# A change to a kernel

A Trainium2 kernel in Tile. Each change is traced through the code before it is run; then its result is given, and at the end why.

## The inputs

The reference program's inputs, by name, type and shape:

~~~text
L0_attn_a_x: float32 [8, 512, 128]
L0_attn_a_time_maa_x: float32 [128]
L0_attn_a_time_maa_w: float32 [128]
L0_attn_a_time_maa_k: float32 [128]
L0_attn_a_time_maa_v: float32 [128]
L0_attn_a_time_maa_r: float32 [128]
L0_attn_a_time_maa_g: float32 [128]
L0_attn_a_time_maa_w1: float32 [128, 160]
L0_attn_a_time_maa_w2: float32 [5, 32, 128]
L0_attn_a_time_decay: float32 [128]
L0_attn_a_time_decay_w1: float32 [128, 64]
L0_attn_a_time_decay_w2: float32 [64, 128]
L0_attn_a_time_faaaa: float32 [16, 8]
L0_attn_a_W_r: float32 [128, 128]
L0_attn_a_W_k: float32 [128, 128]
L0_attn_a_W_v: float32 [128, 128]
L0_attn_a_W_g: float32 [128, 128]
L0_attn_a_W_o: float32 [128, 128]
L0_attn_a_ln_gamma: float32 [128]
L0_attn_a_ln_beta: float32 [128]
L0_attn_b_Wq: float32 [128, 128]
L0_attn_b_Wk: float32 [128, 128]
L0_attn_b_Wv: float32 [128, 128]
L0_attn_b_Wo: float32 [128, 128]
L0_attn_b_Wqp: float32 [128, 128]
L0_attn_b_Wkp: float32 [128, 128]
L0_attn_b_lambda_raw: float32 [16]
L0_ffn_router_w: float32 [8, 128]
L0_ffn_w1: float32 [8, 256, 128]
L0_ffn_w2: float32 [8, 128, 256]
~~~

## The kernel

This version passes the check below.

~~~python
import math
from contextlib import ExitStack
import concourse.bass as bass
import concourse.tile as tile
from concourse import mybir
from concourse._compat import with_exitstack
FP = mybir.dt.float32
FR = mybir.dt.float32r
BF = mybir.dt.bfloat16
U32 = mybir.dt.uint32
AF = mybir.ActivationFunctionType
ALU = mybir.AluOpType
AX = mybir.AxisListType
PSUM = bass.MemoryType.PSUM
B, T, C = 8, 512, 128
H, K = 16, 8
NT = T // 128
E, F = 8, 256
LN_EPS = 1e-5
GN_EPS = 1e-5 * 8**2
AMP_EPS = 1e-6
SCALE = 1.0 / math.sqrt(K)
PI = 3.1415925
MASKED = -1e30
LOWEST = -3e38
ROUND = 2.0**23
TRIG, LOGS, GELU = "silu_and_others", "natural_log_exp_and_others", "gelu_and_others"
PAIR = 2
TILES = PAIR * T * 2 // 128 + E - 1
COLS = dict(ident=128, tie=64, mean=128, iota=TILES + 1, which=2, reset=E * PAIR * NT)
MIX_COLS = dict(sel=64, block=128, center=128, pmean=128)
BF_COLS = dict(mask=T, before=128, ones=128)
def columns(table):
    at, n = {}, 0
    for name, w in table.items():
        at[name] = slice(n, n + w)
        n += w
    return at, n
@with_exitstack
def hybrid_layer_kernel(
    ctx: ExitStack,
    tc: tile.TileContext,
    x: bass.AP,
    vecs: bass.AP,
    maa_w1: bass.AP,
    maa_w2: bass.AP,
    dec_w1: bass.AP,
    dec_w2: bass.AP,
    w_rkvgo: bass.AP,
    w_attn: bass.AP,
    w_ao: bass.AP,
    router: bass.AP,
    experts: bass.AP,
    consts: bass.AP,
    mix_consts: bass.AP,
    bf_consts: bass.AP,
    out: bass.AP,
    qk_dram: bass.AP,
    mv_dram: bass.AP,
    av_dram: bass.AP,
    xs0_dram: bass.AP,
    xs1_dram: bass.AP,
    ys0_dram: bass.AP,
    ys1_dram: bass.AP,
):
    nc = tc.nc
    xs_dram, ys_dram = (xs0_dram, xs1_dram), (ys0_dram, ys1_dram)
    V, G, A, PE, SP = nc.vector, nc.gpsimd, nc.scalar, nc.tensor, nc.sync
    cp = ctx.enter_context(tc.tile_pool(name="const", bufs=1))
    me = ctx.enter_context(tc.tile_pool(name="moe", bufs=1))
    at = ctx.enter_context(tc.tile_pool(name="feat", bufs=1))
    pe_ = ctx.enter_context(tc.tile_pool(name="pe", bufs=1, space=PSUM))
    pm_ = ctx.enter_context(tc.tile_pool(name="pm", bufs=2, space=PSUM))
    def const(name, shape, src=None, dtype=FP, eng=None, pool=None):
        t = (pool or cp).tile(shape, dtype, tag=name, name=name)
        if src is not None:
            (eng or SP).dma_start(t, src)
        return t
    def bank(name, pool=None, tag="e"):
        return (pool or pe_).tile([128, T], FP, tag=tag, name=name)
    xb = [cp.tile([128, NT, C], FP, tag=f"x{b}", name=f"x{b}") for b in range(B)]
    def load_x(b):
        SP.dma_start(xb[b], x[b].rearrange("(t p) c -> p t c", p=128))
    load_x(0)
    cols, n_cols = columns(COLS)
    cst = const("cst", [128, n_cols], consts, eng=A)
    ident, head_mean = cst[:, cols["ident"]], cst[:, cols["mean"]]
    vec = const("vec", [128, 11], vecs, eng=A)
    maa_x, maa_f, decay, u = vec[:, 0:1], vec[:, 1:6], vec[:, 6:7], vec[:, 7:8]
    gamma, beta, lam_c = vec[:, 8:9], vec[:, 9:10], vec[:, 10:11]
    rwt = const("rwt", [128, E], router)
    wv = const("wv", [128, C], w_attn[:, 4 * C : 5 * C])
    wao = const("wao", [128, C], w_ao)
    bcols, n_bcols = columns(BF_COLS)
    in_bf = const("in_bf", [128, n_bcols], dtype=BF)
    def filled(name, shape, value):
        t = const(name, shape)
        G.memset(t, value)
        return t
    neg_half = filled("neg_half", [128, NT], -0.5)
    euler = filled("euler", [128, PAIR * NT], math.e)
    ones = filled("ones", [128, 1], 1.0)
    amp_eps = filled("amp_eps", [128, 1], AMP_EPS)
    gn_eps = filled("gn_eps", [128, 1], GN_EPS)
    wah = const("wah", [128, 4 * C], dtype=FR)
    wal = const("wal", [128, 4 * C], dtype=FR)
    with tc.tile_pool(name="parts", bufs=1) as pp:
        wa = const("wa", [128, 4 * C], w_attn[:, 0 : 4 * C], pool=pp)
        V.tensor_copy(wah, wa)
        V.tensor_tensor(wal, wa, wah.bitcast(FP), ALU.subtract)
        fb = const("fb", [128, n_bcols], bf_consts, pool=pp)
        V.tensor_copy(in_bf, fb)
        zero = const("zero", [128, C], pool=pp)
        G.memset(zero, 0.0)
        for i in range(2):
            SP.dma_start(
                xs_dram[i].rearrange("(j p) c -> p j c", p=128), zero.unsqueeze(1).to_broadcast([128, TILES, C])
            )
    visit = dict(table=None, load=None, acts=[])
    def follows(ins, before):
        tc.add_manual_dep(
            ins, before.name,
            mybir.DependencyInfo(mybir.DependencyClass.NoSync, mybir.DependencyReason.DATA),
            reason="activation tables",
        )
    def act(table, *args, **kw):
        if table != visit["table"]:
            load = A.preload_act_table_set(table).ins
            for ins in [visit["load"]] * (visit["load"] is not None) + visit["acts"]:
                follows(load, ins)
            visit.update(table=table, load=load, acts=[])
        ins = A.activation(*args, **kw).ins
        follows(ins, visit["load"])
        visit["acts"].append(ins)
    act(GELU, lam_c, lam_c, AF.Tanh)
    G.tensor_scalar(lam_c, lam_c, -0.25, None, ALU.mult)
    G.tensor_scalar(gamma, gamma, -0.25, None, ALU.mult)
    G.tensor_scalar(beta, beta, 0.5, None, ALU.mult)
    def normalized(b, pool, tag="xn", bufs=1):
        def tile_(name, shape, bufs=1):
            return pool.tile([128, NT, *shape], FP, tag=tag + name, name=tag + name, bufs=bufs)
        st, mv, rs, xn = tile_("st", [6]), tile_("mv", [2]), tile_("rs", []), tile_("", [C], bufs)
        for t in range(NT):
            V.bn_stats(st[:, t, :], xb[b][:, t, :])
        for t in range(NT):
            V.bn_aggr(mv[:, t, :], st[:, t, :])
        G.tensor_scalar(rs, mv[:, :, 1], LN_EPS, None, ALU.add)
        G.tensor_tensor(rs, rs, neg_half, ALU.pow)
        for t in range(NT):
            V.tensor_scalar(
                xn[:, t, :], xb[b][:, t, :], mv[:, t, 0:1], rs[:, t : t + 1], ALU.subtract, ALU.mult
            )
        return xn
    def transposed(xn, p):
        for t in range(NT):
            PE.transpose(p[:, t * 128 : (t + 1) * 128], xn[:, t, :], ident)
        return p
    def product(p, wh, wl, xh, xl):
        PE.matmul(p, wh, xh, start=True, stop=False)
        PE.matmul(p, wh, xl, start=False, stop=False)
        PE.matmul(p, wl, xh, start=False, stop=True)
    def run(*lists):
        n = max(map(len, lists), default=0)
        done = [0] * len(lists)
        for i in range(n):
            for k, steps in enumerate(lists):
                while done[k] * n < (i + 1) * len(steps):
                    steps[done[k]]()
                    done[k] += 1
    def last_of_pool():
        return next(
            i for i in reversed(nc.cur_bb.bb.instructions)
            if i.engine == mybir.EngineType.Pool and "Tensor" in type(i).__name__
        )
    group_of = [0]
    def small(name, shape, dtype=FP, bufs=1):
        return me.tile([128, *shape], dtype, tag=f"{name}{len(shape)}", name=name, bufs=bufs)
    def selected(lg, TT):
        other = lg.unsqueeze(2).to_broadcast([128, TT, E, E])
        own = lg.unsqueeze(3).to_broadcast([128, TT, E, E])
        front = small("front", [PAIR * NT, E, E], BF)[:, 0:TT]
        level = small("level", [PAIR * NT, E, E], BF)[:, 0:TT]
        V.tensor_tensor(level, other, own, ALU.is_equal)
        V.tensor_tensor(front, other, own, ALU.is_gt)
        flat = level.rearrange("p t e f -> p t (e f)")
        G.tensor_tensor(flat, flat, cst[:, cols["tie"]].unsqueeze(1).to_broadcast([128, TT, E * E]), ALU.mult)
        G.tensor_tensor(front, front, level, ALU.add)
        ahead = small("ahead", [PAIR * NT, E])[:, 0:TT]
        V.tensor_reduce(ahead, front, AX.X, ALU.add)
        sel = small("sel", [2, PAIR * NT, E])[:, :, 0:TT]
        V.tensor_tensor(
            sel, ahead.unsqueeze(1).to_broadcast([128, 2, TT, E]),
            cst[:, cols["which"]].unsqueeze(2).unsqueeze(3).to_broadcast([128, 2, TT, E]), ALU.is_equal,
        )
        return sel
    def weights(lg, sel, TT):
        own = small("own", [2, PAIR * NT, E])[:, :, 0:TT]
        V.tensor_tensor(own, sel, lg.unsqueeze(1).to_broadcast([128, 2, TT, E]), ALU.mult)
        g = small("gate", [2, PAIR * NT], bufs=3)[:, :, 0:TT]
        V.tensor_reduce(g, own, AX.X, ALU.add)
        d = small("d", [PAIR * NT])[:, 0:TT]
        V.tensor_tensor(d, g[:, 1], g[:, 0], ALU.subtract)
        G.tensor_tensor(d, euler[:, 0:TT], d, ALU.pow)
        V.tensor_scalar(g[:, 0], d, 1.0, None, ALU.add)
        V.reciprocal(g[:, 0], g[:, 0])
        V.tensor_tensor(g[:, 1], d, g[:, 0], ALU.mult)
        return g
    def moe(bs, last):
        turn = group_of[0] % 2
        group_of[0] += 1
        xs, ys = xs_dram[turn], ys_dram[turn]
        TT = NT * len(bs)
        n_tiles = TT * 2 + E - 1
        w = {"xn": []}
        lg = small("lg", [PAIR * NT, E], bufs=2)[:, 0:TT]
        def norm(k):
            xn = normalized(bs[k], me, "xg", 2)
            w["xn"].append(xn)
            xnt = me.tile([128, T], FP, tag="xgt", name="xgt")
            A.copy(xnt, transposed(xn, bank("pt")))
            pl = bank("pl")
            for t in range(NT):
                PE.matmul(
                    pl[:, t * E : (t + 1) * E], xnt[:, t * 128 : (t + 1) * 128], rwt, start=True, stop=True
                )
            V.tensor_copy(lg[:, k * NT : (k + 1) * NT], pl[:, : NT * E].rearrange("p (t e) -> p t e", e=E))
        def rank():
            w["sel"] = sel = selected(lg, TT)
            w["m"] = m = small("m", [E, PAIR * NT], BF)[:, :, 0:TT]
            V.tensor_tensor(m.rearrange("p e t -> p t e"), sel[:, 0], sel[:, 1], ALU.add)
        def place():
            sel, m = w["sel"], w["m"]
            p = bank("pp")
            before, total = (
                p[:, i * E * TT : (i + 1) * E * TT].rearrange("p (e t) -> p e t", e=E) for i in range(2)
            )
            PE.matmul(before, in_bf[:, bcols["before"]], m, start=True, stop=True)
            PE.matmul(total, in_bf[:, bcols["ones"]], m, start=True, stop=True)
            sums = small("sums", [E, PAIR * NT])[:, :, 0:TT]
            reset = cst[:, cols["reset"]].rearrange("p (e t) -> p e t", e=E)[:, :, 0:TT]
            V.tensor_copy(sums, total)
            incl = small("incl", [E, PAIR * NT])[:, :, 0:TT]
            for e in range(E):
                V.tensor_tensor_scan(incl[:, e, :], reset[:, e, :], sums[:, e, :], 0.0, ALU.mult, ALU.add)
            ends = small("ends", [3, E])
            V.tensor_scalar(ends[:, 0], incl[:, :, TT - 1], 1.0 / 128, 63.5 / 128, ALU.mult, ALU.add)
            V.tensor_scalar(ends[:, 0], ends[:, 0], ROUND, ROUND, ALU.add, ALU.subtract)
            V.tensor_tensor_scan(
                ends[:, 1], ones.to_broadcast([128, E]), ends[:, 0], 0.0, ALU.mult, ALU.add
            )
            V.tensor_tensor(ends[:, 2], ends[:, 1], ends[:, 0], ALU.subtract)
            V.tensor_tensor(incl, incl, sums, ALU.subtract)
            V.scalar_tensor_tensor(
                incl, ends[:, 2].unsqueeze(2).to_broadcast([128, E, TT]), 128.0, incl, ALU.mult, ALU.add
            )
            V.tensor_tensor(incl, incl, before, ALU.add)
            own = small("own", [2, PAIR * NT, E])[:, :, 0:TT]
            slot = incl.rearrange("p e t -> p t e").unsqueeze(1).to_broadcast([128, 2, TT, E])
            V.tensor_tensor(own, sel, slot, ALU.mult)
            at_ = small("at", [2, PAIR * NT])[:, :, 0:TT]
            V.tensor_reduce(at_, own, AX.X, ALU.add)
            w["slot"] = slots = small("slots", [2, PAIR * NT], U32, bufs=3)[:, :, 0:TT]
            V.tensor_copy(slots, at_)
            of = small("of", [TILES, E])[0:1, 0:n_tiles]
            V.tensor_tensor(
                of, ends[0:1, 1].unsqueeze(1).to_broadcast([1, n_tiles, E]),
                cst[0:1, cols["iota"]][:, 0:n_tiles].unsqueeze(2).to_broadcast([1, n_tiles, E]), ALU.is_le,
            )
            tile_of = small("tile_of", [TILES])[0:1, 0:n_tiles]
            V.tensor_reduce(tile_of, of, AX.X, ALU.add)
            w["expert"] = expert = small("expert", [TILES], U32, bufs=3)[0:1, 0:n_tiles]
            V.tensor_scalar(expert, tile_of, E - 1.0, None, ALU.min)
        def weigh():
            w["gate"] = weights(lg, w["sel"], TT)
        def scatter(k, t, i):
            q = k * NT + t
            with tc.issue_after(last_of_pool()):
                ins = G.indirect_dma_start(
                    xs, bass.IndirectOffsetOnAxis(ap=w["slot"][:, i, q : q + 1], axis=0), w["xn"][k][:, t, :], None,
                    bounds_check=n_tiles * 128 - 1,
                ).ins
            key = f"slots of {bs[0]} {last}"
            tc.declare_no_dep(ins, group=key, reason="other slots")
            tc.add_to_no_dep_group(key, ins)
        def fetch(p):
            js = range(2 * p, min(2 * p + 2, n_tiles))
            if p % 2 == 0:
                n = min(4, n_tiles - 2 * p)
                xt = me.tile([128, 4, C], FP, tag="xs", name="xs", bufs=2)
                SP.dma_start(xt[:, 0:n], xs[256 * p : 256 * p + 128 * n].rearrange("(j p) c -> p j c", p=128))
                w["xt", p // 2] = xt, n
            w["wt", p] = []
            for j in js:
                e = SP.value_load(w["expert"][0:1, j : j + 1], min_val=0, max_val=E - 1)
                wt_ = me.tile([128, 2 * F], FP, tag="wt", name="wt", bufs=6)
                SP.dma_start(wt_, experts[bass.ds(e * 128, 128), :])
                w["wt", p].append(wt_)
        def up(p):
            if p % 2 == 0:
                xt, n = w["xt", p // 2]
                px = bank("px", pm_)
                for j in range(n):
                    PE.transpose(px[:, j * 128 : (j + 1) * 128], xt[:, j, :], ident)
                w["xT"] = me.tile([128, 4 * C], FP, tag="xT", name="xT", bufs=2)
                A.copy(w["xT"][:, 0 : n * 128], px[:, 0 : n * 128])
            ws = w["wt", p]
            ph = bank("ph", pm_)
            for j in range(len(ws)):
                s = (2 * (p % 2) + j) * 128
                for i in range(2):
                    r = (2 * j + i) * 128
                    PE.matmul(
                        ph[:, r : r + 128], ws[j][:, i * 128 : (i + 1) * 128], w["xT"][:, s : s + 128],
                        start=True, stop=True,
                    )
            w["h", p] = h = me.tile([128, T], FP, tag="h", name="h", bufs=3)
            act(GELU, h[:, 0 : len(ws) * 256], ph[:, 0 : len(ws) * 256], AF.Gelu)
        def down(p):
            h, ws = w.pop(("h", p)), w.pop(("wt", p))
            py = bank("py", pm_)
            n = len(ws)
            for j in range(n):
                for i in range(2):
                    r = (2 * j + i) * 128
                    PE.matmul(
                        py[:, j * 128 : (j + 1) * 128], h[:, r : r + 128], ws[j][:, F + i * 128 : F + (i + 1) * 128],
                        start=(i == 0), stop=(i == 1),
                    )
            yb = me.tile([128, 2, C], FP, tag="yb", name="yb", bufs=4)
            A.copy(yb[:, 0:n].rearrange("p j c -> p (j c)"), py[:, 0 : n * 128])
            SP.dma_start(ys[256 * p : 256 * p + 128 * n].rearrange("(j p) c -> p j c", p=128), yb[:, 0:n])
        def collect(k, t, i):
            b, q = bs[k], k * NT + t
            yg = me.tile([128, C], FP, tag="yg", name="yg", bufs=6)
            with tc.issue_after(last_of_pool()):
                G.indirect_dma_start(
                    yg, None, ys, bass.IndirectOffsetOnAxis(ap=w["slot"][:, i, q : q + 1], axis=0),
                    bounds_check=n_tiles * 128 - 1,
                )
            V.scalar_tensor_tensor(
                xb[b][:, t, :], yg, w["gate"][:, i, q : q + 1], xb[b][:, t, :], ALU.mult, ALU.add
            )
            if last and t == NT - 1 and i == 1:
                SP.dma_start(out[b].rearrange("(t p) c -> p t c", p=128), xb[b])
        n_pairs = -(-n_tiles // 2)
        ks = range(len(bs))
        sort = [lambda k=k: norm(k) for k in ks] + [rank, place, weigh]
        each = [(k, t, i) for k in ks for t in range(NT) for i in range(2)]
        scatters = [lambda a=a: scatter(*a) for a in each]
        def tiles(lo, hi):
            lo, hi = (min(3 * i, n_pairs) for i in (lo, hi))
            def step(p):
                if p == lo:
                    fetch(p)
                if p < hi:
                    up(p)
                if p > lo:
                    down(p - 1)
                if p + 1 < hi:
                    fetch(p + 1)
            return [lambda p=p: step(p) for p in range(lo, hi + 1)]
        return sort, scatters, tiles, [lambda a=a: collect(*a) for a in each]
    def dense(b):
        w = {}
        TT = NT
        def norm():
            xn = normalized(b, me, "xg", 2)
            w["xT"] = me.tile([128, T], FP, tag="xgt", name="xgt")
            A.copy(w["xT"], transposed(xn, bank("pt")))
        def gates():
            xnt = w["xT"]
            pl = bank("pl")
            for t in range(NT):
                PE.matmul(
                    pl[:, t * E : (t + 1) * E], xnt[:, t * 128 : (t + 1) * 128], rwt, start=True, stop=True
                )
            lg = small("lg", [PAIR * NT, E], bufs=2)[:, 0:TT]
            V.tensor_copy(lg, pl[:, : NT * E].rearrange("p (t e) -> p t e", e=E))
            sel = selected(lg, TT)
            g = weights(lg, sel, TT)
            w["gate"] = gate = small("all_gates", [NT, E])
            own = small("own", [2, PAIR * NT, E])[:, :, 0:TT]
            V.tensor_tensor(own, sel, g.unsqueeze(3).to_broadcast([128, 2, TT, E]), ALU.mult)
            V.tensor_tensor(gate, own[:, 0], own[:, 1], ALU.add)
        def fetch(e):
            w["wt", e] = wt_ = me.tile([128, 2 * F], FP, tag="wt", name="wt", bufs=6)
            SP.dma_start(wt_, experts[e * 128 : (e + 1) * 128, :])
        def up(e):
            for i in range(2):
                ph = bank("ph", pm_)
                PE.matmul(ph, w["wt", e][:, i * 128 : (i + 1) * 128], w["xT"], start=True, stop=True)
                w["h", e, i] = h = me.tile([128, T], FP, tag="h", name="h", bufs=3)
                act(GELU, h, ph, AF.Gelu)
        def down(e):
            py = bank("py")
            for t in range(NT):
                s = slice(t * 128, (t + 1) * 128)
                for i in range(2):
                    PE.matmul(
                        py[:, s], w["h", e, i][:, s], w["wt", e][:, F + i * 128 : F + (i + 1) * 128],
                        start=(i == 0), stop=(i == 1),
                    )
            for t in range(NT):
                V.scalar_tensor_tensor(
                    xb[b][:, t, :], py[:, t * 128 : (t + 1) * 128], w["gate"][:, t, e : e + 1], xb[b][:, t, :],
                    ALU.mult, ALU.add,
                )
                if e == E - 1:
                    SP.dma_start(out[b, t * 128 : (t + 1) * 128], xb[b][:, t, :])
        def step(e):
            if e < E:
                fetch(e)
                up(e)
            if e > 0:
                down(e - 1)
        return [norm, gates] + [lambda e=e: step(e) for e in range(E + 1)]
    class Group:
        def __init__(self, bs, last):
            self.sort, self.scatters, self.tiles, self.collects = moe(bs, last)
    def features(b):
        w = {}
        def norm():
            xn = normalized(b, at)
            p = transposed(xn, bank("pt"))
            w["xnt"] = xnt = at.tile([128, T], FP, tag="xnt", name="xnt")
            A.copy(xnt, p)
            w["xh"] = at.tile([128, T], FR, tag="xh", name="xh")
            A.copy(w["xh"], p)
            w["xl"] = at.tile([128, T], FR, tag="xl", name="xl")
            V.tensor_tensor(w["xl"], xnt, w["xh"].bitcast(FP), ALU.subtract)
        def projected(i):
            p = bank("pj")
            s = slice(i * C, (i + 1) * C)
            product(p, wah[:, s], wal[:, s], w["xh"], w["xl"])
            return p
        def wide(tag):
            return at.tile([128, 2, T], FP, tag=tag, name=tag)
        def part(f, full, times=1.0):
            hi = at.tile([128, 2, T], FR, tag="hi", name="hi")
            G.tensor_scalar(hi, full, times, 1.0, ALU.mult, ALU.mult)
            lo = at.tile([128, 2, T], FR, tag="lo", name="lo")
            V.scalar_tensor_tensor(lo, full, times, hi.bitcast(FP), ALU.mult, ALU.subtract)
            for i, src in enumerate((hi, lo)):
                r = 24 * i + 8 * f
                for side in range(2):
                    SP.dma_start(
                        qk_dram[b, side, r : r + 8].rearrange("d h t -> h d t"), src[:, side, :].bitcast(FP)
                    )
        def raws():
            w["raw"], w["y"] = wide("t1"), wide("t2")
            for i in range(2):
                p = projected(i)
                A.copy(w["raw"][:, i, :], p)
                A.activation(w["y"][:, i, :], p, AF.Abs)
            part(0, w["raw"])
        def values():
            p = bank("pv")
            for t in range(NT):
                s = slice(t * 128, (t + 1) * 128)
                PE.matmul(p[:, s], w["xnt"][:, s], wv, start=True, stop=True)
            v = at.tile([128, T], FP, tag="v", name="v")
            A.copy(v, p)
            SP.dma_start(av_dram[b], v.rearrange("p (t c) -> p t c", c=C))
        def softplus():
            raw, y = w["raw"], w["y"]
            act(LOGS, y, y, AF.Exp, scale=-1.0)
            w["amp"], w["d"] = amp, d = wide("t3"), wide("t4")
            act(LOGS, amp, y, AF.Ln, bias=ones)
            V.tensor_scalar(d, y, 1.0, 1.0, ALU.add, ALU.subtract)
            G.tensor_tensor(d, y, d, ALU.subtract)
            V.scalar_tensor_tensor(d, raw, 0.0, d, ALU.max, ALU.add)
            V.tensor_tensor(amp, amp, d, ALU.add)
            A.activation(y, amp, AF.Square)
            w["m"] = wide("t1")
            for i in range(2):
                p = bank("pq")
                PE.matmul(p, head_mean, y[:, i, :], start=True, stop=True)
                A.activation(w["m"][:, i, :], p, AF.Identity, bias=amp_eps)
        def normed():
            y, amp, d = w["y"], w["amp"], w["d"]
            act(LOGS, y, w["m"], AF.Ln)
            act(LOGS, y, y, AF.Exp, scale=-0.5)
            A.activation(d, y, AF.Square)
            V.tensor_tensor(d, w["m"], d, ALU.mult)
            V.scalar_tensor_tensor(y, d, 3.0, y, ALU.subtract, ALU.mult)
            for i, c in enumerate((lam_c, neg_half[:, 0:1])):
                V.scalar_tensor_tensor(amp[:, i, :], amp[:, i, :], c, y[:, i, :], ALU.mult, ALU.mult)
        def tanhs():
            w["th"] = wide("t1")
            for i in range(2):
                act(GELU, w["th"][:, i, :], projected(2 + i), AF.Tanh)
        def phases():
            th, sn, amp = w["th"], wide("t4"), w["amp"]
            act(TRIG, sn, th, AF.Sin, scale=PI)
            act(TRIG, th, th, AF.Sin, scale=PI / 2)
            V.tensor_tensor(sn, sn, amp, ALU.mult)
            part(2, sn)
            A.activation(th, th, AF.Square)
            V.scalar_tensor_tensor(th, th, 0.5, amp, ALU.subtract, ALU.mult)
            part(1, th, -2.0)
        return [norm, raws, values], [softplus, normed], [tanhs], [phases]
    firsts = [Group((2 * g, 2 * g + 1), False) for g in range(B // 2)]
    seconds = [Group(bs, True) for bs in ((0, 1), (2, 3), (4, 5), (6,))]
    none = ([], [], [], [])
    taken = [
        (firsts[0], 3, {3: (0, 4), 4: (4, 16)}, {4: (0, 2), 5: (2, 4)}, {6: (0, 8), 7: (8, 16)}),
        (firsts[1], 5, {5: (0, 4), 6: (4, 16)}, {6: (0, 2), 7: (2, 4)}, {8: (0, 16)}),
        (firsts[2], 7, {7: (0, 4), 8: (4, 16)}, {8: (0, 2), 10: (2, 4)}, {10: (0, 8), 11: (8, 16)}),
        (firsts[3], 9, {9: (0, 4), 10: (4, 16)}, {12: (0, 2), 14: (2, 4)}, {14: (0, 8), 15: (8, 16)}),
        (seconds[0], 13, {13: (0, 6), 14: (6, 16)}, {16: (0, 2), 18: (2, 4)}, {18: (0, 6), 19: (6, 12), 20: (12, 16)}),
        (seconds[1], 17, {17: (0, 6), 18: (6, 16)}, {20: (0, 2), 22: (2, 4)}, {22: (0, 6), 23: (6, 12), 24: (12, 16)}),
        (seconds[2], 21, {21: (0, 6), 22: (6, 16)}, {24: (0, 4)}, {24: (0, 16)}),
        (seconds[3], 23, {24: (0, 8)}, {}, {}),
    ]
    def beside(turn):
        sort, scatters, tiles_, collects = [], [], [], []
        for group, sorted_, scattered, tiled, collected in taken:
            if turn in collected:
                lo, hi = collected[turn]
                collects += group.collects[lo:hi]
            if turn == sorted_:
                sort += group.sort
            if turn in scattered:
                lo, hi = scattered[turn]
                scatters += group.scatters[lo:hi]
            if turn in tiled:
                tiles_ += group.tiles(*tiled[turn])
        return sort, scatters, tiles_, collects
    with (
        tc.tile_pool(name="rwc", bufs=1) as rc,
        tc.tile_pool(name="rw1", bufs=1) as rw,
        tc.tile_pool(name="rw2", bufs=2) as rw2,
        tc.tile_pool(name="pmm", bufs=3, space=PSUM) as mm,
        tc.tile_pool(name="prc", bufs=1, space=PSUM) as pr,
        tc.tile_pool(name="pyt", bufs=1, space=PSUM) as py,
    ):
        mcols, n_mcols = columns(MIX_COLS)
        mst = const("mst", [128, n_mcols], mix_consts, eng=A, pool=rc)
        sel_j = mst[:, mcols["sel"]].rearrange("p (a m) -> p a m", a=2)
        block, center, pmean = (mst[:, mcols[n]] for n in ("block", "center", "pmean"))
        mw1 = const("mw1", [128, 160], maa_w1, eng=A, pool=rc)
        mw2a = const("mw2a", [128, C], maa_w2[0:128, :], eng=A, pool=rc)
        mw2b = const("mw2b", [32, C], maa_w2[128:160, :], eng=A, pool=rc)
        dw1 = const("dw1", [128, 64], dec_w1, eng=A, pool=rc)
        dw2 = const("dw2", [64, C], dec_w2, eng=A, pool=rc)
        wt = const("wt", [128, 5, C], w_rkvgo, eng=A, pool=rc)
        w_r, w_k, w_v, w_g, w_o = (wt[:, i, :] for i in range(5))
        for b in range(1, B):
            load_x(b)
        kept = {}
        def mix_inputs(b):
            w = {}
            def mbank(name):
                return bank(name, mm, "mm")
            def norm():
                xn = normalized(b, rw)
                xnt = rw2.tile([128, T + 1], FP, tag="xnt", name="xnt")
                G.memset(xnt[:, 0:1], 0.0)
                A.copy(xnt[:, 1 : T + 1], transposed(xn, mbank("pt")))
                w["xn"] = xnt[:, 1 : T + 1]
                w["xx"] = xx = rw.tile([128, T], FP, tag="xx", name="xx")
                G.tensor_tensor(xx, xnt[:, 0:T], w["xn"], ALU.subtract)
                w["xm"] = rw.tile([128, T], FP, tag="xm", name="xm")
                V.scalar_tensor_tensor(w["xm"], xx, maa_x, w["xn"], ALU.mult, ALU.add)
            def tanhs():
                pa = mbank("pa")
                PE.matmul(pa, mw1[:, 0:128], w["xm"], start=True, stop=True)
                w["ma"] = rw.tile([128, T], FP, tag="ma", name="ma")
                act(GELU, w["ma"], pa, AF.Tanh)
                pb = mbank("pb")
                PE.matmul(pb[0:32, :], mw1[:, 128:160], w["xm"], start=True, stop=True)
                w["mb"] = rw.tile([32, T], FP, tag="mb", name="mb")
                act(GELU, w["mb"], pb[0:32, :], AF.Tanh)
            def mixed(f):
                pf = mbank("pf")
                if f < 4:
                    s = slice(32 * f, 32 * f + 32)
                    PE.matmul(pf, mw2a[s, :], w["ma"][s, :], start=True, stop=True)
                else:
                    PE.matmul(pf, mw2b, w["mb"], start=True, stop=True)
                xf = rw.tile([128, T], FP, tag="xf", name="xf", bufs=3)
                V.scalar_tensor_tensor(xf, pf, maa_f[:, f : f + 1], w["xx"], ALU.add, ALU.mult)
                G.tensor_tensor(xf, xf, w["xn"], ALU.add)
                w[f] = xf
            def projected(f, weight):
                p = mbank("p")
                PE.matmul(p, weight, w[f], start=True, stop=True)
                return p
            def decays():
                pd = mbank("pd")
                PE.matmul(pd[0:64, :], dw1, w[0], start=True, stop=True)
                w["td"] = rw.tile([64, T], FP, tag="td", name="td")
                act(GELU, w["td"], pd[0:64, :], AF.Tanh)
            def kept_as(name, f, weight):
                p = projected(f, weight)
                w[name] = rw2.tile([128, T], FP, tag=name, name=name)
                A.copy(w[name], p)
            def values():
                kept_as("vt", 2, w_v)
                for m in range(4):
                    SP.dma_start(mv_dram[b, :, :, m].rearrange("h a t -> a h t"), w["vt"][32 * m : 32 * m + 32])
                w["vr"] = []
                src = mv_dram[b].rearrange("h a m t -> h (a m t)")
                for jp in range(K // 2):
                    vr = rw.tile([128, 2, T], FP, tag="vr", name="vr", bufs=5)
                    SP.dma_start(
                        vr.rearrange("p j t -> p (j t)"),
                        src[:, 2 * jp * T : (2 * jp + 2) * T].unsqueeze(1).to_broadcast([H, K, 2 * T]),
                    )
                    w["vr"].append(vr)
            def bonus():
                w["ruk"] = rw2.tile([128, T], FP, tag="ruk", name="ruk")
                V.scalar_tensor_tensor(w["ruk"], w["rt"], u, w["kt"], ALU.mult, ALU.mult)
            def gate():
                p = projected(4, w_g)
                w["g"] = rw2.tile([128, T], FP, tag="g", name="g")
                act(GELU, w["g"], p, AF.Tanh, scale=0.5)
                V.scalar_tensor_tensor(w["g"], w["g"], 1.0, p, ALU.add, ALU.mult)
            def exps():
                pw = mbank("pw")
                PE.matmul(pw, dw2, w["td"], start=True, stop=True)
                wd = rw2.tile([128, T], FP, tag="wd", name="wd")
                act(LOGS, wd, pw, AF.Exp, bias=decay)
                act(LOGS, wd, wd, AF.Exp, scale=-1.0)
                w["wd"] = wd
                kept[b] = w
            return [
                norm,
                tanhs,
                lambda: (mixed(0), mixed(2)),
                lambda: (decays(), mixed(1)),
                lambda: (values(), mixed(3)),
                lambda: (kept_as("kt", 1, w_k), mixed(4)),
                lambda: (kept_as("rt", 3, w_r), bonus(), gate()),
            ], [exps]
        def recur(b):
            w = kept[b]
            kvs = []
            def states(jp):
                if jp == 0:
                    w["yt"] = bank("yt", py, "yt")
                yt = w["yt"]
                kv = rw.tile([128, 2, T], FP, tag="kv", name="kv", bufs=3)
                V.tensor_tensor(kv, w["vr"][jp], w["kt"].unsqueeze(1).to_broadcast([128, 2, T]), ALU.mult)
                S = rw.tile([128, 2, T + 1], FP, tag="S", name="S", bufs=2)
                G.memset(S[:, :, 0:1], 0.0)
                for j in range(2):
                    V.tensor_tensor_scan(S[:, j, 1 : T + 1], w["wd"], kv[:, j, :], 0.0, ALU.mult, ALU.add)
                G.tensor_tensor(kv, S[:, :, 0:T], w["rt"].unsqueeze(1).to_broadcast([128, 2, T]), ALU.mult)
                kvs.append(kv)
                if jp % 2:
                    for m in range(4):
                        PE.matmul(
                            yt[32 * m : 32 * m + 32, :], sel_j[:, jp // 2, :], kvs[-2 + m // 2][:, m % 2, :],
                            start=(jp == 1), stop=(jp == 3),
                        )
            def centered():
                p = bank("pb", pr)
                PE.matmul(p, block, w["ruk"], start=True, stop=True)
                y = rw.tile([128, T], FP, tag="yn", name="y")
                V.tensor_tensor(y, p, w["vt"], ALU.mult)
                V.tensor_tensor(y, w["yt"], y, ALU.add)
                w["yc"] = yc = bank("yc", py, "yt")
                PE.matmul(yc, center, y, start=True, stop=True)
                sq = rw.tile([128, T], FP, tag="sq", name="sq")
                A.activation(sq, yc, AF.Square)
                w["p"] = bank("pv", pr)
                PE.matmul(w["p"], pmean, sq, start=True, stop=True)
            def normed():
                ri = rw.tile([128, T], FP, tag="sq", name="ri")
                act(LOGS, ri, w["p"], AF.Ln, bias=gn_eps)
                act(LOGS, ri, ri, AF.Exp, scale=-0.5)
                yn = rw.tile([128, T], FP, tag="yn", name="yn")
                A.activation(yn, ri, AF.Square)
                V.scalar_tensor_tensor(yn, w["p"], GN_EPS, yn, ALU.add, ALU.mult)
                V.scalar_tensor_tensor(ri, yn, 3.0, ri, ALU.subtract, ALU.mult)
                V.scalar_tensor_tensor(yn, w["yc"], gamma, ri, ALU.mult, ALU.mult)
                V.scalar_tensor_tensor(yn, yn, beta, w["g"], ALU.add, ALU.mult)
                po = bank("po", pr)
                for t in range(NT):
                    s = slice(t * 128, (t + 1) * 128)
                    PE.matmul(po[:, s], yn[:, s], w_o, start=True, stop=True)
                V.tensor_tensor(xb[b], po.rearrange("p (t c) -> p t c", c=C), xb[b], ALU.add)
            return [lambda jp=jp: states(jp) for jp in range(K // 2)] + [centered], [normed]
        for i in range(B + 1):
            r1 = mix_inputs(i) if i < B else ([], [])
            r2 = recur(i - 1) if 0 <= i - 1 < B else ([], [])
            p = features(i - 7) if 0 <= i - 7 < B else none
            sort, scatters, tiles_, collects = beside(i)
            run(r1[0], sort + scatters if sort else scatters, collects, r2[0], p[0])
            run(tiles_)
            run(r1[1] + p[1], r2[1])
            run(p[2])
            run(p[3])
    with (
        tc.tile_pool(name="atc", bufs=1) as ac,
        tc.tile_pool(name="at2", bufs=2) as at2,
        tc.tile_pool(name="ate", bufs=4) as ae,
        tc.tile_pool(name="atsa", bufs=2, space=PSUM) as psa,
        tc.tile_pool(name="atsb", bufs=2, space=PSUM) as psb,
        tc.tile_pool(name="ato", bufs=1, space=PSUM) as po_,
    ):
        NB = 4
        qs = [ac.tile([128, 4, T], FR, tag=f"qs{i}", name=f"qs{i}") for i in range(NB)]
        ks = [ac.tile([128, 4, T], FR, tag=f"ks{i}", name=f"ks{i}") for i in range(NB)]
        for i in range(NB):
            V.tensor_copy(ks[i][96:98].rearrange("p h t -> p (h t)"), ones[96:98].to_broadcast([2, 4 * T]))
        va = ac.tile([128, NT, H, 32], FP, tag="va", name="va")
        G.memset(va, 0.0)
        G.memset(va[:, :, :, 8:9], 1.0)
        mask_of_query = in_bf[:, bcols["mask"]]
        def load_v(b):
            v = at2.tile([128, NT, C], FP, tag="v", name="v", bufs=1)
            SP.dma_start(v, av_dram[b])
            A.copy(va[:, :, :, 0:8].rearrange("p t h d -> p (t h) d"), v.rearrange("p t (h d) -> p (t h) d", d=K))
        def load(n):
            b, g = divmod(n, 4)
            hs = slice(4 * g, 4 * g + 4)
            q, k = qs[n % NB], ks[n % NB]
            for dst, side, src in (
                (q[0:48], 0, slice(0, 48)), (k[0:48], 1, slice(0, 48)), (k[48:96], 1, slice(0, 48)),
                (q[48:72], 0, slice(24, 48)), (q[72:96], 0, slice(0, 24)),
            ):
                SP.dma_start(dst.bitcast(FP), qk_dram[b, side, src, hs, :])
        def maxima(n):
            q, k = qs[n % NB], ks[n % NB]
            top = at2.tile([128, 4, NT], FP, tag="top", name="top", bufs=2)
            def block(h, ibs):
                sc = bank("sa", psa)
                for ib in ibs:
                    at0 = 256 if ib == 1 else 0
                    w = max(256, (ib + 1) * 128)
                    PE.matmul(
                        sc[:, at0 : at0 + w], q[0:96, h, ib * 128 : (ib + 1) * 128], k[0:96, h, 0:w],
                        start=True, stop=True,
                    )
                for ib in ibs:
                    at0 = 256 if ib == 1 else 0
                    w = (ib + 1) * 128
                    masked = at2.tile([128, T], BF, tag="masked", name="masked")
                    V.tensor_tensor_reduce(
                        masked[:, 0:w], sc[:, at0 : at0 + w], mask_of_query[:, T - w : T], 1.0, LOWEST,
                        ALU.add, ALU.max, top[:, h, ib : ib + 1],
                    )
            def end():
                p = bank("pm")
                PE.transpose(p[0:16, 0:128], top.rearrange("p h i -> p (h i)"), ident)
                m = at2.tile([16, 2, 128], FR, tag="m", name="m")
                A.mul(m[:, 0, :], p[0:16, 0:128], -1.0)
                V.scalar_tensor_tensor(
                    m[:, 1, :], p[0:16, 0:128], -1.0, m[:, 0, :].bitcast(FP), ALU.mult, ALU.subtract
                )
                for i in range(2):
                    SP.dma_start(
                        q[96 + i : 97 + i].rearrange("p h (i t) -> p (h i) t", i=NT).bitcast(FP),
                        m[:, i, :].bitcast(FP),
                    )
            return [(lambda h=h, ibs=ibs: block(h, ibs)) for h in range(4) for ibs in ((0, 1), (2,), (3,))], end
        ao_of = {}
        def attend(n):
            b, g = divmod(n, 4)
            q, k = qs[n % NB], ks[n % NB]
            po = bank("po", po_, "po")
            exs = {}
            def block(jb, hp):
                i0 = jb * 128
                n = T - i0
                ex = ae.tile([128, 2, T], FP, tag="ex", name="ex")
                d = 0 if n >= 256 else 128
                for a in range(2):
                    h = 2 * hp + a
                    sc = bank("sb", psb)
                    PE.matmul(
                        sc[:, 0 : n + d], k[0:98, h, i0 : i0 + 128], q[0:98, h, T - n - d : T], start=True, stop=True
                    )
                    act(LOGS, ex[:, a, 0:n], sc[:, d : d + n], AF.Exp, scale=SCALE)
                G.affine_select(
                    ex[:, :, 0:128], ex[:, :, 0:128], pattern=[[0, 2], [1, 128]], compare_op=ALU.is_ge, fill=0.0,
                    base=0, channel_multiplier=-1,
                )
                exs[jb, hp] = ex
            def mix(jb):
                i0 = jb * 128
                for h in range(4):
                    PE.matmul(
                        po[32 * h : 32 * h + 32, i0:T], va[:, jb, 4 * g + h, :], exs[jb, h // 2][:, h % 2, 0 : T - i0],
                        start=(jb == 0), stop=(jb == NT - 1),
                    )
            def end():
                os_ = at2.tile([128, T], FP, tag="os", name="os")
                A.copy(os_, po)
                pt = bank("pto")
                for t in range(NT):
                    PE.transpose(pt[:, t * 128 : (t + 1) * 128], os_[:, t * 128 : (t + 1) * 128], ident)
                pq = pt.rearrange("p (t h d) -> p (t h) d", t=NT, h=4)
                rec = at2.tile([128, NT * 4], FP, tag="rec", name="rec")
                V.reciprocal(rec, pq[:, :, 8])
                if g == 0:
                    ao_of[b] = at2.tile([128, NT, 4, 4 * K], FP, tag="ao", name="ao", bufs=1)
                ao = ao_of[b]
                V.tensor_tensor(
                    ao[:, :, g, :].rearrange("p t (h d) -> p t h d", d=K),
                    pt.rearrange("p (t h d) -> p t h d", t=NT, h=4)[:, :, :, 0:K],
                    rec.rearrange("p (t h) -> p t h", h=4).unsqueeze(3).to_broadcast([128, NT, 4, K]),
                    ALU.mult,
                )
                if g < 3:
                    return
                pa = bank("pa")
                for t in range(NT):
                    PE.transpose(
                        pa[:, t * 128 : (t + 1) * 128], ao[:, t, :, :].rearrange("p g d -> p (g d)"), ident
                    )
                aot = at2.tile([128, T], FP, tag="os", name="aot")
                A.copy(aot, pa)
                pw = bank("pw")
                for t in range(NT):
                    s = slice(t * 128, (t + 1) * 128)
                    PE.matmul(pw[:, s], aot[:, s], wao, start=True, stop=True)
                V.tensor_tensor(xb[b], pw.rearrange("p (t c) -> p t c", c=C), xb[b], ALU.add)
            return block, mix, end
        UNITS = 4 * B
        def tops(*units):
            steps = []
            for n in units:
                if n < UNITS:
                    blocks, end = maxima(n)
                    steps += blocks + [end]
            return steps
        load_v(0)
        for n in range(4):
            load(n)
        run(tops(0, 1, 2))
        following = features(2)
        run(following[0])
        for i in range(B):
            p = following or none
            following = features(i + 3) if i + 3 < B else none
            u = 4 * i
            for g in range(4):
                n = u + g
                half = g // 2
                if g % 2 == 0:
                    sort, scatters, tiles_, collects = beside(B + 1 + 2 * i + half)
                    m = 0 if sort else len(scatters) // 2
                    c = len(collects) if sort else len(collects) // 2
                    beside_ = (
                        (collects[:c], scatters[:m], sort + (p[1] if half == 0 else following[0])),
                        (collects[c:], scatters[m:]),
                    )
                if g == 0 and i > 0:
                    load_v(i)
                if g == 2:
                    run(tiles_ + p[2], tops(n + 2, n + 3))
                    run(p[3])
                block, mix, end = attend(n)
                steps = []
                for j in range(8):
                    jb, hp = divmod(j, 2)
                    steps.append(lambda jb=jb, hp=hp: block(jb, hp))
                    if j % 2 == 0 and j > 0:
                        steps.append(lambda jb=jb: mix(jb - 1))
                steps.append(lambda: mix(NT - 1))
                run(steps, tops(n + 3) if g in (0, 3) else [], *beside_[g % 2])
                end()
                if n + 4 < UNITS:
                    load(n + 4)
        run(seconds[3].tiles(0, 4), dense(7))
        run(seconds[3].collects)
def _constants(np):
    def filled(table):
        at, n = columns(table)
        return at, np.zeros((128, n), np.float32)
    head = np.arange(128) // K
    same = (head[:, None] == head[None, :]).astype(np.float32)
    e, t, at = np.arange(E), np.arange(PAIR * NT), np.arange(128)
    cols, c = filled(COLS)
    c[:, cols["ident"]] = np.eye(128)
    c[:, cols["tie"]] = (e[None, :] < e[:, None]).astype(np.float32).reshape(1, 64)
    c[:, cols["mean"]] = same / K
    c[:, cols["iota"]] = np.arange(TILES + 1)
    c[:, cols["which"]] = np.arange(2)
    c[:, cols["reset"]] = np.broadcast_to(t > 0, (E, PAIR * NT)).reshape(1, -1)
    order = _order(np)
    phead = head[order]
    psame = (phead[:, None] == phead[None, :]).astype(np.float32)
    mcols, m = filled(MIX_COLS)
    sel = np.zeros((128, 2, 32), np.float32)
    for a in range(2):
        sel[at, a, 16 * a + head] = 1.0
    m[:, mcols["sel"]] = sel.reshape(128, 64)
    m[:, mcols["block"]] = head[:, None] == phead[None, :]
    m[:, mcols["center"]] = np.eye(128) - psame / K
    m[:, mcols["pmean"]] = psame / K
    bcols, f = filled(BF_COLS)
    mask = np.zeros((128, T), np.float32)
    mask[:, T - 128 :] = np.where(at[None, :] <= at[:, None], 0.0, MASKED)
    f[:, bcols["mask"]] = mask
    f[:, bcols["before"]] = at[:, None] < at[None, :]
    f[:, bcols["ones"]] = 1.0
    return c, m, f
def _order(np):
    order = np.zeros(C, np.int64)
    for h in range(H):
        for j in range(K):
            order[32 * (j % 4) + 16 * (j // 4) + h] = h * K + j
    return order
def kernel(**inputs):
    import numpy as np
    import concourse.bacc as bacc
    from concourse.bass_utils import run_bass_kernel_spmd
    a = {n: np.asarray(v) for n, v in inputs.items()}
    p, q = "L0_attn_a_", "L0_attn_b_"
    order = _order(np)
    consts, mix_consts, bf_consts = _constants(np)
    w1 = a["L0_ffn_w1"].transpose(0, 2, 1)
    w2 = a["L0_ffn_w2"].reshape(E, C, 2, 128).transpose(0, 3, 2, 1).reshape(E, 128, 2 * C)
    laid = {
        "x": a[p + "x"],
        "vecs": np.stack(
            [a[p + "time_maa_" + n] for n in "xwkvrg"]
            + [a[p + "time_decay"], a[p + "time_faaaa"].reshape(C), a[p + "ln_gamma"][order], a[p + "ln_beta"][order]]
            + [np.repeat(a[q + "lambda_raw"], K)],
            axis=1,
        ),
        "maa_w1": a[p + "time_maa_w1"],
        "maa_w2": a[p + "time_maa_w2"].reshape(160, C),
        "dec_w1": a[p + "time_decay_w1"],
        "dec_w2": a[p + "time_decay_w2"],
        "w_rkvgo": np.stack(
            [a[p + "W_r"], a[p + "W_k"], a[p + "W_v"][:, order], a[p + "W_g"][:, order], a[p + "W_o"][order]], axis=1
        ),
        "w_attn": np.concatenate([a[q + n] for n in ("Wq", "Wk", "Wqp", "Wkp", "Wv")], axis=1),
        "w_ao": a[q + "Wo"],
        "router": a["L0_ffn_router_w"].T,
        "experts": np.concatenate([w1, w2], axis=2).reshape(E * 128, 2 * F),
        "consts": consts,
        "mix_consts": mix_consts,
        "bf_consts": bf_consts,
    }
    nc = bacc.Bacc("TRN2", target_bir_lowering=False, num_devices=1)
    arrays, args = {}, []
    for name, v in laid.items():
        v = np.ascontiguousarray(v)
        arrays[f"in_{name}_dram"] = v
        args.append(
            nc.dram_tensor(f"in_{name}_dram", v.shape, mybir.dt.from_np(v.dtype), kind="ExternalInput").ap()
        )
    args.append(nc.dram_tensor("out_dram", (B, T, C), FP, kind="ExternalOutput").ap())
    for name, shape in (
        ("qk_dram", (B, 2, 6 * K, H, T)),
        ("mv_dram", (B, H, 2, 4, T)),
        ("av_dram", (B, 128, NT, C)),
        ("xs0_dram", (TILES * 128, C)),
        ("xs1_dram", (TILES * 128, C)),
        ("ys0_dram", (TILES * 128, C)),
        ("ys1_dram", (TILES * 128, C)),
    ):
        args.append(nc.dram_tensor(name, shape, FP, kind="Internal").ap())
    with tile.TileContext(nc, schedule_with_timeline_sim=True) as tc:
        hybrid_layer_kernel(tc, *args)
    r = run_bass_kernel_spmd(nc, [arrays], core_ids=[0])
    return r.results[0]["out_dram"]
~~~

## The check

Each version is built for the chip and then run in the instruction-level simulator with its race detector on. The run must end, and the outputs must be finite and agree with the reference within bounds. A version can fail by a data race, a semaphore race, a deadlock, NaN or inf, wrong values, a read of memory that it has not written, or a refusal by the build. The simulator fills memory that was never written with NaN and refuses most reads of bytes that still belong to an earlier tile. Tile gives a tile its slot at its first write; tiles of one tag take their slots in the order in which the code first writes them, while other ready work may be reordered; a deadlock over slots is found when the kernel is built. The race detector takes semaphore waits and drains, with what follows from them, as order. Queue order serves between TensorE's matmuls and transposes, except in the row-tile case below; on another engine it does not order a compute instruction's write after an earlier compute instruction's read, whatever the distance. It also counts as data races, when nothing orders them, two engines on one PSUM bank and 32-partition quadrant, reads included; two matmuls from different row tiles of one tiling mode into one bank and quadrant; and two Pool instructions in which different Q7 cores both read or both write the same 16 partitions, the cores being counted from each operand's start partition. A wait on an engine's compute instruction covers its earlier compute instructions. Most reads of SBUF or PSUM bytes last written under another tensor's name are refused, padding included.

## Change 1, to the kernel above

~~~diff
--- before.py
+++ after.py
@@ -134,8 +134,11 @@
         visit["acts"].append(ins)
     act(GELU, lam_c, lam_c, AF.Tanh)
     G.tensor_scalar(lam_c, lam_c, -0.25, None, ALU.mult)
-    G.tensor_scalar(gamma, gamma, -0.25, None, ALU.mult)
-    G.tensor_scalar(beta, beta, 0.5, None, ALU.mult)
+    G.tensor_scalar(gamma, gamma, -0.5, None, ALU.mult)
+    def sigmoid(dst, src, scale):
+        act(LOGS, dst, src, AF.Exp, scale=-scale)
+        act(LOGS, dst, dst, AF.Ln, bias=ones[0 : dst.shape[0]])
+        act(LOGS, dst, dst, AF.Exp, scale=-1.0)
     def normalized(b, pool, tag="xn", bufs=1):
         def tile_(name, shape, bufs=1):
             return pool.tile([128, NT, *shape], FP, tag=tag + name, name=tag + name, bufs=bufs)
@@ -547,6 +550,16 @@
         w_r, w_k, w_v, w_g, w_o = (wt[:, i, :] for i in range(5))
         for b in range(1, B):
             load_x(b)
+        sums = bank("sums")
+        for f in range(4):
+            s = slice(32 * f, 32 * f + 32)
+            PE.matmul(sums[:, f : f + 1], mw2a[s, :], ones[s], start=True, stop=True)
+        PE.matmul(sums[:, 4:5], mw2b, ones[0:32], start=True, stop=True)
+        PE.matmul(sums[:, 5:6], dw2, ones[0:64], start=True, stop=True)
+        V.tensor_tensor(maa_f, maa_f, sums[:, 0:5], ALU.subtract)
+        V.tensor_tensor(decay, decay, sums[:, 5:6], ALU.subtract)
+        for m in (mw2a, mw2b, dw2):
+            G.tensor_scalar(m, m, 2.0, None, ALU.mult)
         kept = {}
         def mix_inputs(b):
             w = {}
@@ -566,11 +579,11 @@
                 pa = mbank("pa")
                 PE.matmul(pa, mw1[:, 0:128], w["xm"], start=True, stop=True)
                 w["ma"] = rw.tile([128, T], FP, tag="ma", name="ma")
-                act(GELU, w["ma"], pa, AF.Tanh)
+                sigmoid(w["ma"], pa, 2.0)
                 pb = mbank("pb")
                 PE.matmul(pb[0:32, :], mw1[:, 128:160], w["xm"], start=True, stop=True)
                 w["mb"] = rw.tile([32, T], FP, tag="mb", name="mb")
-                act(GELU, w["mb"], pb[0:32, :], AF.Tanh)
+                sigmoid(w["mb"], pb[0:32, :], 2.0)
             def mixed(f):
                 pf = mbank("pf")
                 if f < 4:
@@ -590,7 +603,7 @@
                 pd = mbank("pd")
                 PE.matmul(pd[0:64, :], dw1, w[0], start=True, stop=True)
                 w["td"] = rw.tile([64, T], FP, tag="td", name="td")
-                act(GELU, w["td"], pd[0:64, :], AF.Tanh)
+                sigmoid(w["td"], pd[0:64, :], 2.0)
             def kept_as(name, f, weight):
                 p = projected(f, weight)
                 w[name] = rw2.tile([128, T], FP, tag=name, name=name)
@@ -614,8 +627,8 @@
             def gate():
                 p = projected(4, w_g)
                 w["g"] = rw2.tile([128, T], FP, tag="g", name="g")
-                act(GELU, w["g"], p, AF.Tanh, scale=0.5)
-                V.scalar_tensor_tensor(w["g"], w["g"], 1.0, p, ALU.add, ALU.mult)
+                sigmoid(w["g"], p, 1.0)
+                V.tensor_tensor(w["g"], w["g"], p, ALU.mult)
             def exps():
                 pw = mbank("pw")
                 PE.matmul(pw, dw2, w["td"], start=True, stop=True)
~~~

### Trace

1. The hunks, in order.
- Hunk 1: `gamma` is scaled by -0.5 in place of -0.25, the `beta` scaling goes, and `sigmoid` is defined as three `LOGS` activations on `dst`, with bias `ones[0 : dst.shape[0]]`.
- Hunk 2: a PSUM tile `sums` [128, 512] fp32 from `pe_`, tag "e", bufs=1. Six matmuls write columns 0 to 5. Two VectorE subtracts update `maa_f` and `decay` in `vec`. Three Pool multiplies double `mw2a`, `mw2b` and `dw2` in place.
- Hunk 3: `ma` [128, 512] and `mb` [32, 512] come from `sigmoid(..., 2.0)`, reading `pa` and `pb` (tag "mm").
- Hunk 4: `td` [64, 512] comes from `sigmoid(..., 2.0)`, reading `pd`.
- Hunk 5: `g` comes from `sigmoid(..., 1.0)` and is multiplied by `p`.

2. Does `sigmoid` compute the logistic function? The first activation gives exp(-s·x), the second ln(1 + exp(-s·x)), the third exp(-ln(1 + exp(-s·x))) = 1/(1 + exp(-s·x)). That is sigmoid(s·x). Exp and Ln both belong to `natural_log_exp_and_others`, the set named by `LOGS`. The bias slices have 128, 32 and 64 partitions from partition 0, equal to those of `ma`, `mb` and `td`. `ones` is written by `G.memset` in `filled` before any of these reads.

3. Does the algebra for the tanh replacements hold? tanh(x) = 2·sigmoid(2x) - 1. In `mixed`, `pf` was Wᵀ·tanh = 2Wᵀ·σ - Wᵀ·1. The new `pf` is (2W)ᵀ·σ, and `xf` is `(pf + maa_f[:, f]) * xx`, so `maa_f[:, f]` must lose Wᵀ·1.
- f = 0 to 3: `sums[:, f]` = `mw2a[32f:32f+32]`ᵀ·1, the same slice `s` that `mixed` uses.
- f = 4: `sums[:, 4]` = `mw2b`ᵀ·1.
- `sums[:, 5]` = `dw2`ᵀ·1 is taken from `decay`, the bias in `act(LOGS, wd, pw, AF.Exp, bias=decay)`.

The sums need the undoubled weights. The matmuls are written before `G.tensor_scalar(m, m, 2.0, ...)`, so the Pool write follows a TensorE read of the same tile, and Tile puts a semaphore on that cross-engine dependency. The arithmetic agrees.

4. Does the gate scaling agree? The old `g` was (tanh(p/2) + 1)·p = 2·σ(p)·p, and the new one is σ(p)·p, half as large. In `normed`, `ri` becomes (yn - 3)·ri ≈ -2r. The old product was (yc·(-0.25γ)·(-2r) + 0.5β)·2·silu = (yc·γ·r + β)·silu. The new one is (yc·(-0.5γ)·(-2r) + β)·silu, which is the same value. `V.tensor_tensor(w["g"], w["g"], p, ALU.mult)` has one PSUM input, which is legal. Its read of `p` follows ScalarE's first read of `p` through the chain of writes to `g`.

5. Can the exponential overflow? exp(-2x) passes the fp32 range only for x below about -44, and exp(-p) for p below about -88. The inputs are projections of normalised rows. The weight magnitudes are not in the printed lines, so this stays a remote possibility and no more.

6. Slot and first reads of `sums`. Tag "e" has one slot. The `Group` constructors only build closures and issue nothing to it, so `sums` is the first tile written under that tag. Its last reader is the subtract on `decay`. The next "e" tile is `bank("pt")` in the sort at turn 3, which waits for a release that depends on nothing later. No slot cycle forms, and no PSUM bank is added. The subtracts read columns 0:5 and 5:6 on all 128 partitions, and each column is written by a matmul with M = 128. Every matmul has `start=True, stop=True`. A start clears written-bits, not data, and nothing accumulates, so earlier columns keep their values.

7. The six matmuls by hand, all with output in one bank, partitions 0 to 127, so all four quadrants.
- f = 0: operands at partitions 0:32, K = 32, row tile 0, column 0.
- f = 1: partitions 32:64, row tile 32, column 1.
- f = 2: partitions 64:96, row tile 64, column 2.
- f = 3: partitions 96:128, row tile 96, column 3.
- `mw2b`: partitions 0:32, row tile 0, column 4.
- `dw2`: partitions 0:64, K = 64, row tile 0 of a different size, column 5.

The Trainium skill, "TensorE: Matmul & The Clock Gate", states that the row position is where the operands start in SBUF, at 0, 32, 64 or 96, and that matmuls in distinct row groups run concurrently. `mw2a[s, :]` and `ones[s]` share their start partition, so the position is legal.

8. Is anything between f = 0 and f = 1? The first five matmuls share one tiling mode (32 rows, 128 columns) and sit next to each other in the TensorE queue. The Trainium skill, "PSUM — Partial Sum Buffer", states that different row tiles may not access one bank at the same time, that software must synchronise them, and that two such writes into one bank and quadrant gave error 1004 or silently wrong sums at 1 to 2 columns. The code has no reader of `sums` between the matmuls and no manual dependency. Tile gives two TensorE writes into one tile queue order only, and the check does not accept queue order across different row tiles of one tiling mode in one bank and quadrant. The waits these matmuls carry are on the `mw2a` and `mw2b` loads and the `ones` memset, none of which covers an earlier matmul. So f = 0 (row tile 0) and f = 1 (row tile 32) write the same bank and quadrants unordered. The pairs (1, 2), (2, 3) and (3, `mw2b`) repeat it. This is a data race on any schedule, since every order of these writes puts different row tiles in one bank.

9. Why does `mixed` not meet the same rule? It uses the same row slices, but each f takes its own tile through `pf = mbank("pf")`. Live tiles do not share a bank, and a reused slot waits for the VectorE read of the earlier tile. In `states`, the four matmuls into `yt` differ by column tile, with all 128 rows, and write separate quadrants. The new block alone puts several row tiles into one tile.

10. Remaining places.
- The Pool doubling is in place from partition 0, so each Q7 core reads and writes its own 16 partitions.
- The subtracts write `vec` columns 1:6 and 6:7 after the load, and later readers are tracked on that tile.
- The table order in `act` follows trace order. `sigmoid` now joins `LOGS` visits, and the edges still point from later to earlier instructions, so no cycle arises.
- The removed `beta` multiply carried no wait that others need, as `beta` is read after the `vec` load.
- The matmuls have a one-column fp32 output. The Trainium skill gives N at most 512 and a 4-byte PSUM write type, both met. It does not say whether one column is refused.

11. Weighing. The values, the slots and the written-bits check out, and overflow is only possible. The row-tile conflict in `sums` is certain. A refusal by the build would come earlier, but no printed line or stated rule calls for one. The forecast is a data race between the `sums` matmuls from different row tiles into one PSUM bank.

Verdict before the run: it fails with a data race (chance of passing: 8 in 100).

### Result

The version failed with a data race.

~~~text
PsumBankConflict: PSUM bank conflict (core 0): PE WRITE(sums_168) and the earlier PE WRITE(sums_168) both use PSUM bank 0, partitions 0-31, and nothing orders them: the earlier instruction is PE instruction #6 and engine PE is only synchronized with PE instructions through #4. PSUM collision: two Tensor Engine matmuls from different row tiles (stationary operands at SBUF partitions 0 and 32, tiling mode 32x128) write the same PSUM bank quadrant (partitions 0-127 and 0-127) without ordering. The PE array runs different row tiles of one tiling mode concurrently; on trn2 this is NRT error 1004 (PSUM_COLLISION) at 4 or more fp32 columns per matmul and silently wrong sums at 1-2 columns.
Prior Instruction I-169 :  PE Matmult wait:S[DMAHW3_49]>=48 out=[dt.float32@sums_168_set:[[512, 128], [1, 1]]] in=[dt.float32@ones_94_set:[[1, 32], [1, 1]], dt.float32@mw2a_151_set:[[128, 32], [1, 128]]] start_tensor_calc=True stop_tensor_calc=True tile_size=(32, 128) tile_position=(0, 0) 
Current Instruction I-170 :  PE Matmult out=[dt.float32@sums_168_set+1:[[512, 128], [1, 1]]] in=[dt.float32@ones_94_set+32:[[1, 32], [1, 1]], dt.float32@mw2a_151_set+4096:[[128, 32], [1, 128]]] start_tensor_calc=True stop_tensor_calc=True tile_size=(32, 128) tile_position=(32, 0) 
~~~

## Trying a fix

Step 8 already found this fault. The message's #6 and the next matmul are f = 0 and f = 1: positions (0, 0) and (32, 0) in mode 32x128, both into `sums_168`, bank 0, with PE synchronized only through #4. A repair must give each row tile its own PSUM tile, as `mixed` does.

~~~diff
--- before.py
+++ after.py
@@ -551,12 +551,13 @@
         for b in range(1, B):
             load_x(b)
-        sums = bank("sums")
+        def less_sum(dst, weight, one):
+            p = bank("sums", mm, "mm")
+            PE.matmul(p[:, 0:1], weight, one, start=True, stop=True)
+            V.tensor_tensor(dst, dst, p[:, 0:1], ALU.subtract)
         for f in range(4):
             s = slice(32 * f, 32 * f + 32)
-            PE.matmul(sums[:, f : f + 1], mw2a[s, :], ones[s], start=True, stop=True)
-        PE.matmul(sums[:, 4:5], mw2b, ones[0:32], start=True, stop=True)
-        PE.matmul(sums[:, 5:6], dw2, ones[0:64], start=True, stop=True)
-        V.tensor_tensor(maa_f, maa_f, sums[:, 0:5], ALU.subtract)
-        V.tensor_tensor(decay, decay, sums[:, 5:6], ALU.subtract)
+            less_sum(maa_f[:, f : f + 1], mw2a[s, :], ones[s])
+        less_sum(maa_f[:, 4:5], mw2b, ones[0:32])
+        less_sum(decay, dw2, ones[0:64])
         for m in (mw2a, mw2b, dw2):
             G.tensor_scalar(m, m, 2.0, None, ALU.mult)
~~~

Each sum now has its own tile of tag "mm". Three slots lie in separate banks, and sums four to six reuse them only after the subtract that read the earlier matmul, so row tiles meet in no bank unordered. No PSUM is added, and each subtract depends only on its own matmul, so no slot cycle forms. What remains is a fault hidden behind the first: the accuracy of the `sigmoid` chain near the router's choices, or an exponential out of range. Chance of passing: 85 in 100.

The patched version passed the check.

The pass confirms that separate `sums` tiles cure the fault; the patched version was not run on a chip. "A repair must give each row tile its own PSUM tile" is too strong: a semaphore wait between the matmuls would also do. "Each subtract depends only on its own matmul" omits the load of `vec`. Six subtracts replace two, and the last three matmuls each wait for a slot. No other printed place needs mending.

## Why change 1 failed

The rule is the one of the PSUM page that step 8 names: different row tiles may not access one bank at the same time, and software must order them. Queue order does not do so. Before the change, each output of `mixed` had its own tile from `pf = mbank("pf")`, and a reused slot waited for its VectorE reader. A chip would be harmed: that page reports silently wrong sums at 1-2 columns, and these matmuls write one (not run on a chip).

The trace in hindsight. The forecast of a data race was right. Steps 7 and 8 decided it: they placed f = 0 and f = 1 in different row tiles of one bank. The further pairs of step 8 are not named by the message; they follow from the same rule, and the patched version separates them too. The result settles step 10's doubt: the one-column output was built. That step should not have called the question open, since the PSUM page that step 8 uses reports matmuls of 1-2 columns that ran. Step 5 rested on unprinted weight magnitudes; the patched version keeps `sigmoid` and passed, which closes overflow and the algebra of steps 2 to 4 for the test's inputs, in the simulator only.

To carry over. When a change adds matmuls whose operands are sliced at different 32-partition starts, check whether their outputs share a PSUM tile: separate columns of one bank and quadrant can still collide unless a wait or an explicit drain orders the matmuls, since queue order does not order different row tiles of one tiling mode.
